# First full hand-synchronised Bass kernel for the block: layer norm, NVFP4 fake-quantised 3x3 convolution, second layer norm and a dense top-2 mixture of experts

A Trainium2 kernel in raw Bass, reviewed for correctness before it was run.

## The reference

~~~python
import numpy as np
import jax
import jax.numpy as jnp
def _softmax(x, axis=-1):
    return jax.nn.softmax(x, axis=axis)
def _gelu(x):
    return jax.nn.gelu(x, approximate=True)
def _silu(x):
    return jax.nn.silu(x)
def _sigmoid(x):
    return jax.nn.sigmoid(x)
def _layernorm(x, axis=-1, eps=1e-05):
    m = jnp.mean(x, axis=axis, keepdims=True)
    v = jnp.var(x, axis=axis, keepdims=True)
    return (x - m) / jnp.sqrt(v + eps)
def _scatter_add(tgt, idx, src, axis=0):
    return tgt.at[idx].add(src)
def _segment_sum(src, seg, n):
    return jax.ops.segment_sum(src, seg, n)
kernel_name = 'mk_metaformer_d1_conv_nchw256_r4_e2d788'
def setup_inputs(seed: int=0):
    np.random.seed(seed)
    _w = jnp.asarray
    def _rec_inputs():
        import jax
        import jax.numpy as jnp
        _gk = jax.random.key(seed)
        x = -0.000125 + 0.9999 * jax.random.normal(jax.random.fold_in(_gk, 1), (32, 64, 16, 16), jnp.float32)
        return x
    x = _rec_inputs()
    def _L0_conv_setup():
        import jax, jax.numpy as jnp
        import numpy as np
        _E2M1_GRID = np.array([0.0, 0.5, 1.0, 1.5, 2.0, 3.0, 4.0, 6.0], dtype=np.float32)
        _E2M1_MIDS = np.array([0.25, 0.75, 1.25, 1.75, 2.5, 3.5, 5.0], dtype=np.float32)
        _BLOCK = 16
        def fake_quant_nvfp4(t):
            shape = t.shape
            v = t.reshape(-1, _BLOCK)
            amax = jnp.max(jnp.abs(v), axis=-1, keepdims=True)
            exp = jnp.ceil(jnp.log2(jnp.maximum(amax, jnp.float32(1e-30)) / 6.0))
            scale = jnp.where(amax > 0, jnp.exp2(exp), jnp.float32(1.0))
            u = v / scale
            a = jnp.abs(u)
            grid = jnp.asarray(_E2M1_GRID, dtype=t.dtype)
            mids = jnp.asarray(_E2M1_MIDS, dtype=t.dtype)
            idx = jnp.digitize(a, mids)
            q = jnp.sign(u) * grid[idx]
            return (q * scale).reshape(shape)
        key = jax.random.key(seed)
        kx, kw = jax.random.split(key)
        x = jax.random.normal(kx, (32, 64, 16, 16), dtype=jnp.float32)
        w = jax.random.normal(kw, (64, 64, 3, 3), dtype=jnp.float32) * 0.05
        return {'x': x, 'w': w}
    _L0_conv_all = _L0_conv_setup()
    _L0_conv_in = {k: v for k, v in _L0_conv_all.items() if k in ('w',)}
    del _L0_conv_all
    def _L0_ffn_setup():
        import jax, jax.numpy as jnp
        import numpy as np
        B, T, D, H, E = (16, 1024, 64, 128, 8)
        key = jax.random.key(seed)
        ks = jax.random.split(key, 5)
        x = jax.random.normal(ks[0], (B, T, D), dtype=jnp.float32)
        gate_w = jax.random.normal(ks[1], (D, E), dtype=jnp.float32) * 0.02
        gate_b = jnp.zeros((E,), dtype=jnp.float32)
        W1 = jax.random.normal(ks[2], (E, D, H), dtype=jnp.float32) * 0.02
        b1 = jnp.zeros((E, H), dtype=jnp.float32)
        W2 = jax.random.normal(ks[3], (E, H, D), dtype=jnp.float32) * 0.02
        b2 = jnp.zeros((E, D), dtype=jnp.float32)
        return {'x': x, 'gate_w': gate_w, 'gate_b': gate_b, 'W1': W1, 'b1': b1, 'W2': W2, 'b2': b2}
    _L0_ffn_all = _L0_ffn_setup()
    _L0_ffn_in = {k: v for k, v in _L0_ffn_all.items() if k in ('gate_w', 'gate_b', 'W1', 'b1', 'W2', 'b2')}
    del _L0_ffn_all
    return {'x': x, 'L0_conv_w': _L0_conv_in['w'], 'L0_ffn_gate_w': _L0_ffn_in['gate_w'], 'L0_ffn_gate_b': _L0_ffn_in['gate_b'], 'L0_ffn_W1': _L0_ffn_in['W1'], 'L0_ffn_b1': _L0_ffn_in['b1'], 'L0_ffn_W2': _L0_ffn_in['W2'], 'L0_ffn_b2': _L0_ffn_in['b2']}
def reference(x, L0_conv_w, L0_ffn_gate_w, L0_ffn_gate_b, L0_ffn_W1, L0_ffn_b1, L0_ffn_W2, L0_ffn_b2):
    import jax
    import jax.numpy as jnp
    def _L0_conv_ref(x, w):
        import jax, jax.numpy as jnp
        import numpy as np
        _E2M1_GRID = np.array([0.0, 0.5, 1.0, 1.5, 2.0, 3.0, 4.0, 6.0], dtype=np.float32)
        _E2M1_MIDS = np.array([0.25, 0.75, 1.25, 1.75, 2.5, 3.5, 5.0], dtype=np.float32)
        _BLOCK = 16
        def fake_quant_nvfp4(t):
            shape = t.shape
            v = t.reshape(-1, _BLOCK)
            amax = jnp.max(jnp.abs(v), axis=-1, keepdims=True)
            exp = jnp.ceil(jnp.log2(jnp.maximum(amax, jnp.float32(1e-30)) / 6.0))
            scale = jnp.where(amax > 0, jnp.exp2(exp), jnp.float32(1.0))
            u = v / scale
            a = jnp.abs(u)
            grid = jnp.asarray(_E2M1_GRID, dtype=t.dtype)
            mids = jnp.asarray(_E2M1_MIDS, dtype=t.dtype)
            idx = jnp.digitize(a, mids)
            q = jnp.sign(u) * grid[idx]
            return (q * scale).reshape(shape)
        qx = fake_quant_nvfp4(x)
        qw = fake_quant_nvfp4(w)
        return jax.lax.conv_general_dilated(qx, qw, window_strides=(1, 1), padding=((1, 1), (1, 1)), dimension_numbers=('NCHW', 'OIHW', 'NCHW'))
    def _L0_ffn_ref(x, gate_w, gate_b, W1, b1, W2, b2):
        import jax, jax.numpy as jnp
        import numpy as np
        B, T, D, H, E = (16, 1024, 64, 128, 8)
        Bb, Tt, Dd = x.shape
        Ee = gate_w.shape[1]
        xf = x.reshape(-1, Dd)
        N = xf.shape[0]
        logits = xf @ gate_w + gate_b
        probs = jax.nn.softmax(logits, axis=-1)
        top2_vals, top2_idx = jax.lax.top_k(probs, 2)
        cw = jnp.zeros((N, Ee), dtype=xf.dtype).at[jnp.arange(N)[:, None], top2_idx].add(top2_vals)
        def step(acc, params):
            w1, bb1, w2, bb2, we = params
            h = jax.nn.gelu(xf @ w1 + bb1, approximate=False)
            y = h @ w2 + bb2
            return (acc + we[:, None] * y, None)
        out, _ = jax.lax.scan(step, jnp.zeros_like(xf), (W1, b1, W2, b2, cw.T))
        return out.reshape(Bb, Tt, Dd)
    def _gn(v, G=32, eps=1e-05):
        B_, C_, H_, W_ = v.shape
        g = v.reshape(B_, G, C_ // G, H_, W_)
        m = jnp.mean(g, axis=(2, 3, 4), keepdims=True)
        s = jnp.var(g, axis=(2, 3, 4), keepdims=True)
        return ((g - m) / jnp.sqrt(s + eps)).reshape(v.shape)
    def _ln_c(v, eps=1e-06):
        m = jnp.mean(v, axis=1, keepdims=True)
        s = jnp.var(v, axis=1, keepdims=True)
        return (v - m) / jnp.sqrt(s + eps)
    def _ln_t(v, eps=1e-05):
        m = jnp.mean(v, axis=-1, keepdims=True)
        s = jnp.var(v, axis=-1, keepdims=True)
        return (v - m) / jnp.sqrt(s + eps)
    def _to_tokens(v):
        B_, C_, H_, W_ = v.shape
        return v.reshape(B_, C_, H_ * W_).transpose(0, 2, 1)
    def _from_tokens(t, like):
        B_, C_, H_, W_ = like.shape
        return t.transpose(0, 2, 1).reshape(B_, C_, H_, W_)
    x = x + _L0_conv_ref(_ln_c(x), L0_conv_w)
    t = _to_tokens(x)
    t = t + _L0_ffn_ref(_ln_t(t), L0_ffn_gate_w, L0_ffn_gate_b, L0_ffn_W1, L0_ffn_b1, L0_ffn_W2, L0_ffn_b2)
    x = _from_tokens(t, x)
    return x
_drawn_inputs = setup_inputs
def setup_inputs(seed=0):
    import zlib
    import numpy as np
    out = dict(_drawn_inputs(seed))
    spreads = {'L0_ffn_gate_b': (0.0, 0.666), 'L0_ffn_b1': (0.0, 0.8), 'L0_ffn_b2': (0.0, 0.592)}
    factors = {'L0_ffn_gate_w': 5.115, 'L0_ffn_W1': 8.0, 'L0_ffn_W2': 8.0}
    for name, (base, spread) in spreads.items():
        noise = np.random.default_rng([zlib.crc32(name.encode()), seed]).standard_normal(out[name].shape)
        drawn = base * np.exp(spread * noise) if base else spread * noise
        out[name] = jnp.asarray(drawn.astype(out[name].dtype))
    for name, factor in factors.items():
        out[name] = (out[name] * factor).astype(out[name].dtype)
    return out
~~~

## The kernel

A first version; none has passed the check yet.

The kernel keeps all activations in SBUF as two images by 64 channels on 128 partitions and works through eight chunks of 512 columns, one PSUM bank per chunk. Centring and transposing are done together by a matmul against a centring matrix. Activations are quantised by a magic-number add and subtract, and the convolution is nine accumulating matmuls against block-diagonal tap weights built once on the chip. The expert layer splits tokens and weights into fp16 high and low halves, gates eight experts with broadcast top-2 weights, and pipelines first product, Gelu, weighting and second product over a ring of PSUM bank pairs. All ordering across engines is by explicit semaphores, with rolled loops on most engines.

~~~python
import concourse.bass as bass
from concourse import mybir
from contextlib import ExitStack
IMAGES, CH, SIDE = 32, 64, 16
PIX = SIDE * SIDE
EXPERTS, HIDDEN = 8, 128
TAPS = 9
PAIRS = IMAGES // 2
NCH = 8
COLS = PAIRS * PIX
W = COLS // NCH
TILES = W // 128
GROUPS = 2 * TILES
CTOK = GROUPS * 128
BLK = 16
PAD = SIDE + 2
HALF_IN = CH // 2
WBLK = HALF_IN * TAPS // BLK
LN1_EPS, LN2_EPS = 1e-6, 1e-5
UNITS = EXPERTS
P_RING = 4
H_PAIR = [0, 1, 2, 0, 1, 2, 0, 1]
G2_LAG = 2
EXP_MASK = 0x7F800000
MANT_TOP = 0x00400000
SIGN_BIT = -0x80000000
ABS_MASK = 0x7FFFFFFF
MAGIC = 1.5 * 2.0 ** 22
ONE_BITS_2 = 0x7F000000
BELOW_4_3 = 1.33333325386047363281
AMAX_FLOOR = 1e-30
WSCALE = 2.0 ** 13
E2M1_MIDS = (5.0, 3.5, 2.5, 1.75, 1.25, 0.75, 0.25)
def program(nc, x, conv_w, gate_w, gate_b, W1, b1, W2, b2, out):
    fp32, fp16, bf16 = mybir.dt.float32, mybir.dt.float16, mybir.dt.bfloat16
    i32, u32 = mybir.dt.int32, mybir.dt.uint32
    ALU, ACT, AX = mybir.AluOpType, mybir.ActivationFunctionType, mybir.AxisListType
    ds = bass.ds
    x_d = x.rearrange("(q r) c h w -> (r c) q (h w)", r=2)
    out_d = out.rearrange("(q r) c h w -> (r c) q (h w)", r=2)
    cw_d = conv_w.rearrange("o (f i) a b -> f o (i a b)", f=2)
    W1_d = W1.rearrange("e d h -> d e h")
    W2_d = W2.rearrange("e h d -> h e d")
    row_of = lambda v: v.rearrange("(a n) -> a n", a=1)
    ctx = ExitStack()
    with ctx:
        def sb(name, shape, dt=fp32):
            return ctx.enter_context(nc.sbuf_tensor(name, shape, dt))
        def sem(name):
            return ctx.enter_context(nc.semaphore(name))
        x_sb = sb("x_sb", [128, COLS])
        x2 = sb("x2", [128, COLS])
        work = sb("work", [128, COLS])
        p_sb = work[:, :].rearrange("p (k n) -> p k n", k=P_RING)
        xn = sb("xn", [128, COLS])
        qpad = sb("qpad", [128, PAIRS, PAD, PAD], bf16)
        hl = sb("hl", [128, NCH, GROUPS, 2, CH], fp16)
        xT = sb("xT", [128, NCH * CTOK], fp16)
        ssum = sb("ssum", [128, NCH, GROUPS])
        std = sb("std", [128, NCH, GROUPS])
        rstd = sb("rstd", [128, NCH, GROUPS])
        amax = sb("amax", [128, W // BLK])
        bscale = sb("bscale", [128, W // BLK])
        logit = sb("logit", [128, NCH, GROUPS, EXPERTS])
        lmax = sb("lmax", [128, NCH, GROUPS])
        ex = sb("ex", [128, NCH, GROUPS, EXPERTS])
        lcur = sb("lcur", [128, GROUPS, EXPERTS])
        top = sb("top", [128, GROUPS, 8])
        topi = sb("topi", [128, GROUPS, 8], u32)
        esum = sb("esum", [128, GROUPS])
        rsum = sb("rsum", [128, GROUPS])
        sel1 = sb("sel1", [128, GROUPS, EXPERTS])
        sel2 = sb("sel2", [128, GROUPS, EXPERTS])
        sel = sb("sel", [128, GROUPS, EXPERTS])
        picked = sb("picked", [128, GROUPS, EXPERTS])
        gate = sb("gate", [128, EXPERTS, GROUPS])
        gateT = sb("gateT", [EXPERTS * GROUPS, 128])
        gate8 = sb("gate8", [128, CTOK])
        grow = sb("grow", [1, EXPERTS * CTOK])
        gbc = sb("gbc", [128, EXPERTS, CTOK])
        o_sb = sb("o_sb", [128, 2, W])
        center = sb("center", [128, 128])
        identf = sb("identf", [128, 128])
        identh = sb("identh", [128, 128], fp16)
        stack_id = sb("stack_id", [128, CH], bf16)
        iota_i = sb("iota_i", [128, GROUPS, EXPERTS], i32)
        iota_e = sb("iota_e", [128, GROUPS, EXPERTS])
        eps1 = sb("eps1", [128, 1])
        eps2 = sb("eps2", [128, 1])
        NW = EXPERTS * HIDDEN
        w_raw = sb("w_raw", [128, NW + EXPERTS])
        scratch = gbc[:, :, :].rearrange("p e n -> p (e n)")
        w_sc = scratch[:, 0:NW + EXPERTS]
        w_hi = sb("w_hi", [128, NW + EXPERTS], fp16)
        w_lo = sb("w_lo", [128, NW + EXPERTS], fp16)
        w_amax = sb("w_amax", [128, EXPERTS + 1])
        w_gmax = sb("w_gmax", [128, EXPERTS + 1])
        w_pow = sb("w_pow", [128, EXPERTS + 1])
        w_inv = sb("w_inv", [128, EXPERTS + 1])
        w_back = sb("w_back", [128, EXPERTS + 1])
        w2_sb = sb("w2_sb", [128, EXPERTS, CH])
        b1_raw = sb("b1_raw", [EXPERTS, HIDDEN])
        b1_sb = sb("b1_sb", [128, EXPERTS])
        b2_sb = sb("b2_sb", [128, CH])
        gb_row = sb("gb_row", [1, EXPERTS])
        gb_sb = sb("gb_sb", [128, EXPERTS])
        cw = sb("cw", [128, HALF_IN * TAPS])
        CWN = HALF_IN * TAPS
        cw_u, cw_a, cw_n, cw_m = (scratch[:, 2 * NW + k * CWN:2 * NW + (k + 1) * CWN] for k in range(4))
        cw_max = sb("cw_max", [128, WBLK])
        cw_pow = sb("cw_pow", [128, WBLK])
        cw_inv = sb("cw_inv", [128, WBLK])
        cw_scale = sb("cw_scale", [128, WBLK])
        cw_x = sb("cw_x", [128, TAPS, 2, 2, HALF_IN], bf16)
        cw_bd = sb("cw_bd", [128, TAPS, 2, CH], bf16)
        ps = ctx.enter_context(nc.psum_tensor("ps", [128, 8 * W], fp32))
        ACC, SPARE = 6, 7
        x_in = [sem(f"x_in{c}") for c in range(NCH)]
        w_in = sem("w_in")
        cw_in = sem("cw_in")
        w2_in = sem("w2_in")
        b_in = sem("b_in")
        const_ready = sem("const_ready")
        pool_link = sem("pool_link")
        border_zero = sem("border_zero")
        waits_amax = sem("w_amax_ready")
        w_gmax_ready = sem("w_gmax_ready")
        w_inv_ready = sem("w_inv_ready")
        w_sc_ready = sem("w_sc_ready")
        w_hi_ready = sem("w_hi_ready")
        w_lo_ready = sem("w_lo_ready")
        gb_ready = sem("gb_ready")
        cwx_zero = sem("cwx_zero")
        cwx_ready = sem("cwx_ready")
        cwT_ready = sem("cwT_ready")
        cwbd_ready = sem("cwbd_ready")
        b1T_ready = sem("b1T_ready")
        b1_ready = sem("b1_ready")
        dve_link = sem("dve_link")
        cent1 = sem("cent1")
        sq1 = sem("sq1")
        ss1 = sem("ss1")
        std1 = sem("std1")
        xn1_ready = sem("xn1_ready")
        xnT_ready = sem("xnT_ready")
        magic_ready = sem("magic_ready")
        q_ready = sem("q_ready")
        conv_done = sem("conv_done")
        x2_ready = sem("x2_ready")
        cent2 = sem("cent2")
        sq2 = sem("sq2")
        ss2 = sem("ss2")
        std2 = sem("std2")
        xn2_ready = sem("xn2_ready")
        xh_ready = sem("xh_ready")
        xl_ready = sem("xl_ready")
        hlT_ready = sem("hlT_ready")
        xT_ready = sem("xT_ready")
        logits_done = sem("logits_done")
        z_ready = sem("z_ready")
        exp_ready = sem("exp_ready")
        gate_ready = sem("gate_ready")
        gateT_done = sem("gateT_done")
        gateT_ready = sem("gateT_ready")
        gate8_zero = sem("gate8_zero")
        grow_in = sem("grow_in")
        gate8_in = sem("gate8_in")
        gbc_ready = sem("gbc_ready")
        g1_done = sem("g1_done")
        gelu_done = sem("gelu_done")
        p_ready = sem("p_ready")
        g2_done = sem("g2_done")
        o_ready = sem("o_ready")
        o_stored = [sem("o_stored0"), sem("o_stored1")]
        block = ctx.enter_context(nc.Block())
        def bank(b, n=W):
            return ps[:, ds(b * W, n)]
        def by_group(ap):
            return ap.rearrange("p (g c) -> p g c", c=CH)
        @block.sync
        def _(sp):
            for c in range(NCH):
                sp.dma_start(x_sb[:, c * W:(c + 1) * W].rearrange("p (q n) -> p q n", n=PIX),
                             x_d[:, 2 * c:2 * c + 2, :]).then_inc(x_in[c], 16)
            def gate_rows(c):
                sp.wait_ge(gateT_ready, c + 1)
                if not (isinstance(c, int) and c == 0):
                    sp.wait_ge(gbc_ready, UNITS * c)
                sp.dma_start(grow[0:1, :], gateT[:, :]).then_inc(grow_in, 16)
                if not (isinstance(c, int) and c == 0):
                    sp.wait_ge(g2_done, UNITS * (c - 1) + 1)
                sp.dma_start(gate8[0:EXPERTS, :], gateT[:, :]).then_inc(gate8_in, 16)
            def store(c, slot):
                sp.wait_ge(o_ready, c + 1)
                sp.dma_start(out_d[:, ds(2 * c, 2), :],
                             o_sb[:, slot, :].rearrange("p (q n) -> p q n", n=PIX)).then_inc(o_stored[slot], 16)
            sp.wait_ge(gate8_zero, 1)
            gate_rows(0)
            gate_rows(1)
            with sp.Fori(0, (NCH - 2) // 2) as i:
                for s in range(2):
                    store(2 * i + s, s)
                    gate_rows(2 * i + s + 2)
            store(NCH - 2, 0)
            store(NCH - 1, 1)
            for s in range(2):
                sp.wait_ge(o_stored[s], 16 * (NCH // 2))
        @block.gpsimd
        def _(pool):
            count = [0]
            def link(ins):
                count[0] += 1
                ins.then_inc(pool_link, 1)
                pool.wait_ge(pool_link, count[0])
            pool.memset(center[:, :], 0.0)
            pool.memset(identf[:, :], 0.0)
            link(pool.memset(identh[:, :], 0.0))
            pool.memset(center[0:CH, 0:CH], -1.0 / CH)
            link(pool.memset(center[CH:128, CH:128], -1.0 / CH))
            diag = dict(compare_op=ALU.not_equal, base=0, pattern=[[-1, 128]], channel_multiplier=1)
            pool.affine_select(out=center[:, :], in_=center[:, :], fill=1.0 - 1.0 / CH, **diag).then_inc(const_ready, 1)
            pool.affine_select(out=identf[:, :], in_=identf[:, :], fill=1.0, **diag).then_inc(const_ready, 1)
            pool.affine_select(out=identh[:, :], in_=identh[:, :], fill=1.0, **diag).then_inc(const_ready, 1)
            link(pool.memset(stack_id[:, :], 0.0))
            link(pool.affine_select(out=stack_id[:, :], in_=stack_id[:, :], fill=1.0, compare_op=ALU.not_equal,
                                    base=0, pattern=[[-1, CH]], channel_multiplier=1))
            pool.affine_select(out=stack_id[:, :], in_=stack_id[:, :], fill=1.0, compare_op=ALU.not_equal,
                               base=-CH, pattern=[[-1, CH]], channel_multiplier=1).then_inc(const_ready, 1)
            pool.memset(eps1[:, :], LN1_EPS)
            pool.memset(eps2[:, :], LN2_EPS)
            link(pool.iota(iota_i[:, :, :], pattern=[[0, GROUPS], [1, EXPERTS]], base=0, channel_multiplier=0))
            pool.tensor_copy(iota_e[:, :, :], iota_i[:, :, :]).then_inc(const_ready, 1)
            pool.wait_ge(waits_amax, 1)
            pool.partition_all_reduce(w_gmax[:, :], w_amax[:, :], 128, bass.bass_isa.ReduceOp.max).then_inc(w_gmax_ready, 1)
            pool.memset(qpad[:, :, :, :].rearrange("p a b c -> p (a b c)").bitcast(fp32), 0.0).then_inc(border_zero, 1)
            pool.wait_ge(w_inv_ready, 1)
            pool.tensor_tensor(w_sc[:, 0:NW].rearrange("p (e h) -> p e h", e=EXPERTS),
                               w_raw[:, 0:NW].rearrange("p (e h) -> p e h", e=EXPERTS),
                               w_inv[:, 0:EXPERTS].unsqueeze(2).to_broadcast([128, EXPERTS, HIDDEN]), ALU.mult)
            pool.tensor_tensor(w_sc[:, NW:NW + EXPERTS], w_raw[:, NW:NW + EXPERTS],
                               w_inv[:, EXPERTS:EXPERTS + 1].to_broadcast([128, EXPERTS]), ALU.mult).then_inc(w_sc_ready, 1)
            pool.wait_ge(w_hi_ready, 1)
            pool.tensor_tensor(w_lo[:, :], w_sc[:, :], w_hi[:, :], ALU.subtract).then_inc(w_lo_ready, 1)
            pool.wait_ge(b_in, 64)
            pool.partition_broadcast(gb_sb[:, :], gb_row[0:1, :], 128).then_inc(gb_ready, 1)
            pool.wait_ge(border_zero, 1)
            with pool.Fori(0, NCH) as c:
                pool.wait_ge(magic_ready, c + 1)
                pool.tensor_tensor(qpad[:, ds(2 * c, 2), 1:SIDE + 1, 1:SIDE + 1],
                                   work[:, ds(c * W, W)].rearrange("p (q h w) -> p q h w", q=2, h=SIDE),
                                   xn[:, ds(c * W, W)].rearrange("p (q h w) -> p q h w", q=2, h=SIDE),
                                   ALU.subtract).then_inc(q_ready, 1)
            with pool.Fori(0, NCH) as c:
                pool.wait_ge(xh_ready, c + 1)
                pool.tensor_tensor(hl[:, ds(c, 1), :, 1, :].rearrange("p z (r t) c -> p (z t) r c", r=2),
                                   xn[:, ds(c * W, W)].rearrange("p (t r c) -> p t r c", r=2, c=CH),
                                   hl[:, ds(c, 1), :, 0, :].rearrange("p z (r t) c -> p (z t) r c", r=2),
                                   ALU.subtract).then_inc(xl_ready, 1)
            def broadcast_gates(c):
                pool.wait_ge(grow_in, 16 * (c + 1))
                for e in range(EXPERTS):
                    if not (isinstance(c, int) and c == 0):
                        pool.wait_ge(p_ready, UNITS * (c - 1) + e + 1)
                    pool.partition_broadcast(gbc[:, e, :], grow[0:1, e * CTOK:(e + 1) * CTOK], 128).then_inc(gbc_ready, 1)
            broadcast_gates(0)
            with pool.Fori(1, NCH) as c:
                broadcast_gates(c)
        @block.scalar
        def _(act):
            for half in range(2):
                act.dma_start(cw[half * CH:(half + 1) * CH, :], cw_d[half, :, :]).then_inc(cw_in, 16)
            for half in range(2):
                act.dma_start(w_raw[half * CH:(half + 1) * CH, 0:NW].rearrange("p (e h) -> p e h", e=EXPERTS),
                              W1_d).then_inc(w_in, 16)
                act.dma_start(w_raw[half * CH:(half + 1) * CH, NW:NW + EXPERTS], gate_w).then_inc(w_in, 16)
            act.dma_start(b1_raw[:, :], b1).then_inc(b_in, 16)
            act.dma_start(gb_row[0:1, :], row_of(gate_b)).then_inc(b_in, 16)
            act.wait_ge(gate8_zero, 2)
            act.dma_start(b2_sb[0:EXPERTS, :], b2).then_inc(b_in, 16)
            act.dma_start(w2_sb[:, :, :], W2_d).then_inc(b_in, 16)
            def square(c, centered, squared):
                act.wait_ge(centered, c + 1)
                act.activation(work[:, ds(c * W, W)], bank(c), ACT.Square).then_inc(squared, 1)
            def deviation(c, summed, eps, ready):
                act.wait_ge(summed, c + 1)
                act.activation(std[:, ds(c, 1), :], ssum[:, ds(c, 1), :], ACT.Sqrt, bias=eps[:, 0:1],
                               scale=1.0 / CH).then_inc(ready, 1)
            act.wait_ge(const_ready, 5)
            square(0, cent1, sq1)
            with act.Fori(1, NCH) as c:
                square(c, cent1, sq1)
                deviation(c - 1, ss1, eps1, std1)
            deviation(NCH - 1, ss1, eps1, std1)
            act.wait_ge(w_sc_ready, 1)
            act.activation(w_hi[:, :], w_sc[:, :], ACT.Copy).then_inc(w_hi_ready, 1)
            act.wait_ge(b1T_ready, 1)
            act.activation(b1_sb[:, :], ps[:, SPARE * W:SPARE * W + EXPERTS], ACT.Copy).then_inc(b1_ready, 1)
            act.wait_ge(cwT_ready, 1)
            act.wait_ge(cwx_zero, 1)
            for r in range(2):
                lanes = slice(r * CH, (r + 1) * CH)
                last = act.activation(cw_bd[lanes, :, r, :],
                                      ps[lanes, 5 * W:5 * W + TAPS * CH].rearrange("p (k o) -> p k o", k=TAPS), ACT.Copy)
                last.then_inc(cwbd_ready, 1)
            square(0, cent2, sq2)
            with act.Fori(1, NCH) as c:
                square(c, cent2, sq2)
                deviation(c - 1, ss2, eps2, std2)
            deviation(NCH - 1, ss2, eps2, std2)
            def high_half(c):
                act.wait_ge(xn2_ready, c + 1)
                act.activation(hl[:, ds(c, 1), :, 0, :].rearrange("p z (r t) c -> p (z t) r c", r=2),
                               xn[:, ds(c * W, W)].rearrange("p (t r c) -> p t r c", r=2, c=CH), ACT.Copy).then_inc(xh_ready, 1)
            def take_xT(c):
                act.wait_ge(hlT_ready, c + 1)
                act.activation(xT[:, ds(c * CTOK, CTOK)], ps[:, :].bitcast(fp16)[:, ds(c * CTOK, CTOK)], ACT.Copy).then_inc(xT_ready, 1)
            def exponential(c):
                act.wait_ge(z_ready, c + 1)
                act.activation(ex[:, ds(c, 1), :, :], ex[:, ds(c, 1), :, :], ACT.Exp).then_inc(exp_ready, 1)
            high_half(0)
            high_half(1)
            high_half(2)
            with act.Fori(3, NCH) as c:
                high_half(c)
                take_xT(c - 3)
            for c in range(NCH - 3, NCH):
                take_xT(c)
            with act.Fori(0, NCH) as c:
                exponential(c)
            def take_gateT(c):
                act.wait_ge(gateT_done, c + 1)
                if not (isinstance(c, int) and c == 0):
                    act.wait_ge(grow_in, 16 * c)
                    act.wait_ge(gate8_in, 16 * c)
                act.activation(gateT[:, :], ps[0:EXPERTS * GROUPS, SPARE * W:SPARE * W + 128], ACT.Copy).then_inc(gateT_ready, 1)
            def gelus(c, last=False):
                for u in range(UNITS):
                    act.wait_ge(g1_done, UNITS * c + u + 1)
                    h = bank(2 * H_PAIR[u], 2 * W)
                    act.activation(h, h, ACT.Gelu, bias=b1_sb[:, u:u + 1], scale=w_back[:, u:u + 1]).then_inc(gelu_done, 1)
                    if u == 5 and not last:
                        take_gateT(c + 1)
            take_gateT(0)
            with act.Fori(0, NCH - 1) as c:
                gelus(c)
            gelus(NCH - 1, last=True)
        @block.vector
        def _(dve):
            count = [0]
            base = [0]
            def link(ins):
                count[0] += 1
                ins.then_inc(dve_link, 1)
                dve.wait_ge(dve_link, base[0] + count[0])
            def loop(first, last, per, body):
                start = count[0]
                with dve.Fori(first, last) as c:
                    base[0], count[0] = (c - first) * per + start, 0
                    body(c)
                    assert count[0] == per, count[0]
                base[0], count[0] = 0, start + per * (last - first)
            dve.memset(cw_x[:, :, :, :, :].rearrange("p a b c d -> p (a b c d)").bitcast(fp32), 0.0)
            dve.memset(cw_bd[:, :, :, :].rearrange("p a b c -> p (a b c)").bitcast(fp32), 0.0).then_inc(cwx_zero, 1)
            dve.memset(gate8[:, :], 0.0).then_inc(gate8_zero, 1)
            dve.memset(b2_sb[:, :], 0.0).then_inc(gate8_zero, 1)
            dve.wait_ge(cw_in, 32)
            blocks = lambda t: t[:, :].rearrange("p (b k) -> p b k", k=BLK)
            wide = lambda t: t[:, :].unsqueeze(2).to_broadcast([128, WBLK, BLK])
            link(dve.tensor_reduce(cw_max[:, :], blocks(cw), AX.X, ALU.max, apply_absolute_value=True))
            link(dve.tensor_scalar(cw_max[:, :], cw_max[:, :], AMAX_FLOOR, BELOW_4_3, ALU.max, ALU.mult))
            link(dve.tensor_scalar(cw_pow[:, :].bitcast(i32), cw_max[:, :].bitcast(i32), EXP_MASK, None, ALU.bitwise_and))
            link(dve.tensor_scalar(cw_inv[:, :].bitcast(i32), cw_pow[:, :].bitcast(i32), -1.0, float(ONE_BITS_2), ALU.mult, ALU.add))
            dve.tensor_scalar(cw_scale[:, :], cw_pow[:, :], 0.125, None, ALU.mult)
            link(dve.tensor_scalar(cw_inv[:, :], cw_inv[:, :], 4.0, None, ALU.mult))
            link(dve.tensor_tensor(blocks(cw_u), blocks(cw), wide(cw_inv), ALU.mult))
            link(dve.tensor_scalar(cw_a[:, :].bitcast(i32), cw_u[:, :].bitcast(i32), ABS_MASK, None, ALU.bitwise_and))
            link(dve.tensor_scalar(cw_n[:, :], cw_a[:, :], E2M1_MIDS[0], 2.0, ALU.is_ge, ALU.mult))
            link(dve.scalar_tensor_tensor(cw_m[:, :], cw_a[:, :], E2M1_MIDS[1], cw_n[:, :], ALU.is_ge, ALU.add))
            link(dve.scalar_tensor_tensor(cw_n[:, :], cw_a[:, :], E2M1_MIDS[2], cw_m[:, :], ALU.is_ge, ALU.add))
            link(dve.tensor_scalar(cw_m[:, :], cw_n[:, :], 2.0, None, ALU.mult))
            src, dst = cw_m, cw_n
            for mid in E2M1_MIDS[3:]:
                link(dve.scalar_tensor_tensor(dst[:, :], cw_a[:, :], mid, src[:, :], ALU.is_ge, ALU.add))
                src, dst = dst, src
            dve.tensor_scalar(cw_u[:, :].bitcast(i32), cw_u[:, :].bitcast(i32), SIGN_BIT, None, ALU.bitwise_and)
            link(dve.tensor_scalar(blocks(cw_a), blocks(src), 1.0, None, ALU.mult))
            link(dve.tensor_tensor(blocks(dst), blocks(cw_a), wide(cw_scale), ALU.mult))
            link(dve.tensor_tensor(cw_a[:, :].bitcast(i32), dst[:, :].bitcast(i32), cw_u[:, :].bitcast(i32), ALU.bitwise_or))
            for half in range(2):
                lanes = slice(half * CH, (half + 1) * CH)
                for r in range(2):
                    last = dve.tensor_copy(cw_x[lanes, :, r, half, :],
                                           cw_a[lanes, :].rearrange("p (i k) -> p k i", k=TAPS))
            last.then_inc(cwx_ready, 1)
            dve.wait_ge(w_in, 64)
            dve.tensor_reduce(w_amax[:, 0:EXPERTS], w_raw[:, 0:NW].rearrange("p (e h) -> p e h", e=EXPERTS), AX.X,
                              ALU.max, apply_absolute_value=True)
            dve.tensor_reduce(w_amax[:, EXPERTS:EXPERTS + 1], w_raw[:, NW:NW + EXPERTS], AX.X,
                              ALU.max, apply_absolute_value=True).then_inc(waits_amax, 1)
            def wide_groups(t, c):
                return t[:, ds(c, 1), :].rearrange("p z g -> p (z g)").unsqueeze(2).to_broadcast([128, GROUPS, CH])
            def reduce_squares(c, squared, summed):
                dve.wait_ge(squared, c + 1)
                dve.tensor_reduce(ssum[:, ds(c, 1), :].rearrange("p z g -> p (z g)"),
                                  by_group(work[:, ds(c * W, W)]), AX.X, ALU.add).then_inc(summed, 1)
            def normalise(c, deviations, ready):
                dve.wait_ge(deviations, c + 1)
                link(dve.reciprocal(rstd[:, ds(c, 1), :], std[:, ds(c, 1), :]))
                dve.tensor_tensor(by_group(xn[:, ds(c * W, W)]), by_group(bank(c)), wide_groups(rstd, c),
                                  ALU.mult).then_inc(ready, 1)
            loop(0, NCH, 0, lambda c: reduce_squares(c, sq1, ss1))
            dve.wait_ge(w_gmax_ready, 1)
            link(dve.tensor_scalar(w_gmax[:, :], w_gmax[:, :], AMAX_FLOOR, None, ALU.max))
            link(dve.tensor_scalar(w_pow[:, :].bitcast(i32), w_gmax[:, :].bitcast(i32), EXP_MASK, None, ALU.bitwise_and))
            link(dve.tensor_scalar(w_inv[:, :].bitcast(i32), w_pow[:, :].bitcast(i32), -1.0, float(ONE_BITS_2), ALU.mult, ALU.add))
            dve.tensor_scalar(w_back[:, :], w_pow[:, :], 1.0 / WSCALE, None, ALU.mult)
            link(dve.tensor_scalar(w_inv[:, :], w_inv[:, :], WSCALE, None, ALU.mult))
            dve.engine_nop().then_inc(w_inv_ready, 1)
            loop(0, NCH, 1, lambda c: normalise(c, std1, xn1_ready))
            def magic(c):
                dve.wait_ge(xnT_ready, c + 1)
                blk = lambda a: a.rearrange("p (b k) -> p b k", k=BLK)
                cols = ds(c * W, W)
                m = xn[:, cols]
                link(dve.tensor_reduce(amax[:, :], blk(bank(c)), AX.X, ALU.max, apply_absolute_value=True))
                link(dve.tensor_scalar(amax[:, :], amax[:, :], AMAX_FLOOR, BELOW_4_3 * 2.0 ** 20, ALU.max, ALU.mult))
                link(dve.tensor_scalar(bscale[:, :].bitcast(i32), amax[:, :].bitcast(i32), EXP_MASK, MANT_TOP,
                                       ALU.bitwise_and, ALU.bitwise_or))
                link(dve.tensor_scalar(m.bitcast(i32), bank(c).bitcast(i32), EXP_MASK, None, ALU.bitwise_and))
                link(dve.scalar_tensor_tensor(blk(m), blk(m), MAGIC, bscale[:, :].unsqueeze(2).to_broadcast([128, W // BLK, BLK]),
                                              ALU.mult, ALU.max))
                dve.tensor_tensor(work[:, cols], bank(c), m, ALU.add).then_inc(magic_ready, 1)
            loop(0, NCH, 5, magic)
            def residual(c):
                dve.wait_ge(conv_done, c + 1)
                dve.tensor_tensor(x2[:, ds(c * W, W)], bank(c), x_sb[:, ds(c * W, W)], ALU.add).then_inc(x2_ready, 1)
            loop(0, NCH, 0, residual)
            loop(0, NCH, 0, lambda c: reduce_squares(c, sq2, ss2))
            loop(0, NCH, 1, lambda c: normalise(c, std2, xn2_ready))
            dve.wait_ge(gb_ready, 1)
            def shifted_logits(c):
                dve.wait_ge(logits_done, c + 1)
                l = logit[:, ds(c, 1), :, :].rearrange("p z g e -> p (z g) e")
                link(dve.scalar_tensor_tensor(l, ps[:, ds(c * W, GROUPS * EXPERTS)].rearrange("p (g e) -> p g e", e=EXPERTS),
                                              w_back[:, EXPERTS:EXPERTS + 1],
                                              gb_sb[:, :].unsqueeze(1).to_broadcast([128, GROUPS, EXPERTS]), ALU.mult, ALU.add))
                m = lmax[:, ds(c, 1), :].rearrange("p z g -> p (z g)")
                link(dve.tensor_reduce(m, l, AX.X, ALU.max))
                dve.tensor_tensor(ex[:, ds(c, 1), :, :].rearrange("p z g e -> p (z g) e"), l,
                                  m.unsqueeze(2).to_broadcast([128, GROUPS, EXPERTS]), ALU.subtract).then_inc(z_ready, 1)
            loop(0, NCH, 2, shifted_logits)
            def route_copy(c):
                link(dve.tensor_copy(lcur[:, :, :], logit[:, ds(c, 1), :, :].rearrange("p z g e -> p (z g) e")))
            def route_max(groups):
                for g in groups:
                    last = dve.max(top[:, g, :], lcur[:, g, :])
                link(last)
            def route_index(groups):
                for g in groups:
                    last = dve.max_index(topi[:, g, :], top[:, g, :], lcur[:, g, :])
                link(last)
            def route_gates(c):
                e = ex[:, ds(c, 1), :, :].rearrange("p z g e -> p (z g) e")
                wide_e = lambda a: a.to_broadcast([128, GROUPS, EXPERTS])
                dve.wait_ge(exp_ready, c + 1)
                dve.tensor_reduce(esum[:, :], e, AX.X, ALU.add)
                dve.tensor_tensor(sel1[:, :, :], iota_e[:, :, :], wide_e(topi[:, :, 0:1]), ALU.is_equal)
                link(dve.tensor_tensor(sel2[:, :, :], iota_e[:, :, :], wide_e(topi[:, :, 1:2]), ALU.is_equal))
                dve.reciprocal(rsum[:, :], esum[:, :])
                link(dve.tensor_tensor(sel[:, :, :], sel1[:, :, :], sel2[:, :, :], ALU.add))
                link(dve.tensor_tensor(picked[:, :, :], e, sel[:, :, :], ALU.mult))
                if not (isinstance(c, int) and c == 0):
                    dve.wait_ge(gateT_done, c)
                dve.tensor_tensor(gate[:, :, :].rearrange("p e g -> p g e"), picked[:, :, :],
                                  wide_e(rsum[:, :].unsqueeze(2)), ALU.mult).then_inc(gate_ready, 1)
            def weigh(c, u):
                n = UNITS * c + u
                dve.wait_ge(gelu_done, n + 1)
                dve.wait_ge(gbc_ready, n + 1)
                if not (isinstance(n, int) and n < P_RING):
                    dve.wait_ge(g2_done, n - P_RING + 1)
                dve.tensor_tensor(p_sb[:, u % P_RING, :], bank(2 * H_PAIR[u], 2 * W), gbc[:, u, :],
                                  ALU.mult).then_inc(p_ready, 1)
            def finish(c, slot, stored):
                dve.wait_ge(g2_done, UNITS * (c + 1))
                if stored is not None:
                    dve.wait_ge(o_stored[slot], stored)
                dve.tensor_tensor(o_sb[:, slot, :], bank(ACC), x2[:, ds(c * W, W)], ALU.add).then_inc(o_ready, 1)
            def ffn(c, slot_before, stored, route=True, first=False):
                for u in range(UNITS):
                    weigh(c, u)
                    if u == G2_LAG - 1 and not first:
                        finish(c - 1, slot_before, stored)
                    if route:
                        if u == 0:
                            route_copy(c + 1)
                            route_max(range(GROUPS))
                        if u == 2:
                            route_index(range(GROUPS))
                        if u == 3:
                            route_gates(c + 1)
            route_copy(0)
            route_max(range(GROUPS))
            route_index(range(GROUPS))
            route_gates(0)
            PER = 6
            ffn(0, None, None, first=True)
            ffn(1, 0, None)
            ffn(2, 1, None)
            start = count[0]
            with dve.Fori(1, (NCH - 2) // 2) as i:
                base[0], count[0] = (i - 1) * (2 * PER) + start, 0
                for s in range(2):
                    ffn(2 * i + 1 + s, s, 16 * i)
                assert count[0] == 2 * PER, count[0]
            base[0], count[0] = 0, start + 2 * PER * ((NCH - 2) // 2 - 1)
            ffn(NCH - 1, 0, 16 * (NCH // 2 - 1), route=False)
            finish(NCH - 1, 1, 16 * (NCH // 2 - 1))
        @block.tensor
        def _(pe):
            pe.wait_ge(const_ready, 5)
            def center_chunk(c, src, done):
                for t in range(TILES):
                    col = c * W + t * 128
                    last = pe.matmul(ps[:, col:col + 128], src[:, col:col + 128], center[:, :], start=True, stop=True)
                last.then_inc(done, 1)
            pe.wait_ge(b_in, 64)
            pe.transpose(ps[:, SPARE * W:SPARE * W + EXPERTS], b1_raw[:, :], identf[0:EXPERTS, 0:EXPERTS]).then_inc(b1T_ready, 1)
            pe.wait_ge(cwx_ready, 1)
            for k in range(TAPS):
                last = pe.matmul(ps[:, 5 * W + k * CH:5 * W + (k + 1) * CH],
                                 cw_x[:, k, :, :, :].rearrange("p a b c -> p (a b c)"), stack_id[:, :], start=True, stop=True)
            last.then_inc(cwT_ready, 1)
            for c in range(NCH):
                if c == 5:
                    pe.wait_ge(cwbd_ready, 2)
                    pe.wait_ge(b1_ready, 1)
                pe.wait_ge(x_in[c], 16)
                center_chunk(c, x_sb, cent1)
            for c in range(NCH):
                pe.wait_ge(xn1_ready, c + 1)
                for t in range(TILES):
                    col = c * W + t * 128
                    last = pe.transpose(ps[:, col:col + 128], xn[:, col:col + 128], identf[:, :])
                last.then_inc(xnT_ready, 1)
            with pe.Fori(0, NCH) as c:
                pe.wait_ge(q_ready, c + 1)
                for k in range(TAPS):
                    last = pe.matmul(bank(c), cw_bd[:, k, :, :].rearrange("p r o -> p (r o)"),
                                     qpad[:, ds(2 * c, 2), k // 3:k // 3 + SIDE, k % 3:k % 3 + SIDE],
                                     start=(k == 0), stop=(k == TAPS - 1))
                last.then_inc(conv_done, 1)
            for c in range(NCH):
                pe.wait_ge(x2_ready, c + 1)
                center_chunk(c, x2, cent2)
            def transpose_halves(c):
                pe.wait_ge(xl_ready, c + 1)
                for g in range(GROUPS):
                    col = c * CTOK + g * 128
                    last = pe.transpose(ps[:, :].bitcast(fp16)[:, col:col + 128],
                                        hl[:, c, g, :, :].rearrange("p z c -> p (z c)"), identh[:, :])
                last.then_inc(hlT_ready, 1)
            def logits(c):
                pe.wait_ge(xT_ready, c + 1)
                for g in range(GROUPS):
                    for wgt in (w_hi, w_lo):
                        last = pe.matmul(ps[:, c * W + g * EXPERTS:c * W + (g + 1) * EXPERTS],
                                         xT[:, c * CTOK + g * 128:c * CTOK + (g + 1) * 128], wgt[:, NW:NW + EXPERTS],
                                         start=(wgt is w_hi), stop=(wgt is w_lo))
                last.then_inc(logits_done, 1)
            pe.wait_ge(w_lo_ready, 1)
            for c in range(NCH):
                transpose_halves(c)
                if c >= 2:
                    logits(c - 2)
            logits(NCH - 2)
            logits(NCH - 1)
            def transpose_gates(c):
                pe.wait_ge(gate_ready, c + 1)
                if not (isinstance(c, int) and c == 0):
                    pe.wait_ge(gateT_ready, c)
                pe.transpose(ps[0:EXPERTS * GROUPS, SPARE * W:SPARE * W + 128],
                             gate[:, :, :].rearrange("p e g -> p (e g)"), identf[:, :]).then_inc(gateT_done, 1)
            def first_product(c, u):
                if isinstance(c, int) and c == 0:
                    if u < 3:
                        pe.wait_ge(z_ready, 2 * (u + 1))
                    else:
                        pe.wait_ge(p_ready, u - 2)
                elif u < 2:
                    pe.wait_ge(p_ready, UNITS * c - 1 + u)
                elif u > 2:
                    pe.wait_ge(p_ready, UNITS * c + u - 2)
                for w_half in (w_hi, w_lo):
                    for r in range(2):
                        last = pe.matmul(bank(2 * H_PAIR[u] + r), w_half[:, u * HIDDEN:(u + 1) * HIDDEN],
                                         xT[:, ds(c * CTOK + r * W, W)], start=(w_half is w_hi), stop=(w_half is w_lo))
                last.then_inc(g1_done, 1)
            def second_product(c, u):
                if u == 0:
                    pe.wait_ge(gate8_in, 16 * (c + 1))
                    if not (isinstance(c, int) and c == 0):
                        pe.wait_ge(o_ready, c)
                    for r in range(2):
                        pe.matmul(ps[r * CH:(r + 1) * CH, ACC * W:(ACC + 1) * W], b2_sb[:, :], gate8[:, r * W:(r + 1) * W],
                                  start=True, stop=False)
                pe.wait_ge(p_ready, UNITS * c + u + 1)
                for r in range(2):
                    last = pe.matmul(ps[r * CH:(r + 1) * CH, ACC * W:(ACC + 1) * W], w2_sb[:, u, :],
                                     p_sb[:, u % P_RING, r * W:(r + 1) * W], start=False, stop=(u == UNITS - 1))
                last.then_inc(g2_done, 1)
            def ffn(c, route=True, first=False):
                for u in range(UNITS):
                    first_product(c, u)
                    if u >= G2_LAG:
                        second_product(c, u - G2_LAG)
                    elif not first:
                        second_product(c - 1, u - G2_LAG + UNITS)
                    if u == 5 and route:
                        transpose_gates(c + 1)
            pe.wait_ge(z_ready, NCH)
            transpose_gates(0)
            ffn(0, first=True)
            with pe.Fori(1, NCH - 1) as c:
                ffn(c)
            ffn(NCH - 1, route=False)
            for u in range(UNITS - G2_LAG, UNITS):
                second_product(NCH - 1, u)
def kernel(x, L0_conv_w, L0_ffn_gate_w, L0_ffn_gate_b, L0_ffn_W1, L0_ffn_b1, L0_ffn_W2, L0_ffn_b2):
    import numpy as np
    import concourse.bacc as bacc
    from concourse import mybir as mb
    from concourse.bass_utils import run_bass_kernel_spmd
    nc = bacc.Bacc("TRN2", target_bir_lowering=False, num_devices=1)
    given = dict(x=x, conv_w=L0_conv_w, gate_w=L0_ffn_gate_w, gate_b=L0_ffn_gate_b,
                 W1=L0_ffn_W1, b1=L0_ffn_b1, W2=L0_ffn_W2, b2=L0_ffn_b2)
    arrays = {f"in_{k}": np.ascontiguousarray(v) for k, v in given.items()}
    aps = {k: nc.dram_tensor(f"in_{k}", arrays[f"in_{k}"].shape, mb.dt.from_np(arrays[f"in_{k}"].dtype),
                             kind="ExternalInput").ap() for k in given}
    out = nc.dram_tensor("out", arrays["in_x"].shape, mb.dt.float32, kind="ExternalOutput").ap()
    program(nc, out=out, **aps)
    result = run_bass_kernel_spmd(nc, [arrays], core_ids=[0])
    return result.results[0]["out"]
~~~

## The check

The check is the build for the chip, then a run in the instruction-level simulator with its race detector on. The run must end, and the outputs must be finite and agree with the reference within bounds. The ways it can end:

A. it passes
B. a data race: two accesses to the same memory (SBUF, PSUM or DRAM) that nothing orders, a PSUM bank conflict among them
C. a semaphore race: a wait that different increments can meet, or an increment or clear that is not ordered with a wait and can change what the wait sees
D. deadlock or hang: instructions wait on each other for ever, whether the build finds the cycle, the simulator stops, or the run times out
E. NaN or inf turns up in an output or on the way
F. wrong values: finite, but they differ from the reference by more than the check allows
G. a read of memory that was never written or still holds another tile's data, or an access out of bounds
H. the build refuses the kernel: no space, an operand or instruction that the hardware rules do not allow, or a check of the builder such as low-precision accumulation
I. the chip stops the program with an error

## The review, before the run

**Least trusted place: weight preparation in PSUM banks 5 to 7 against the first centring pass.**

The tensor queue transposes `b1` into bank 7 (`SPARE`). It then writes the conv taps to `ps[:, 5 * W + k * CH ...]`. Nine taps of 64 columns make 576 columns, so they fill bank 5 and 64 columns of bank 6. Centring later reuses these banks, and the code guards the reuse:

`if c == 5: pe.wait_ge(cwbd_ready, 2); pe.wait_ge(b1_ready, 1)`

TensorE therefore issues `center_chunk` 0 to 4, leaving `cent1` at 5, and stops until ScalarE has emptied the banks.

ScalarE's program order is:
- `square(0, cent1, sq1)`.
- A loop over c = 1..7 that calls `square(c, cent1, sq1)`, each waiting `cent1 >= c + 1`.
- `act.wait_ge(w_sc_ready, 1)` and the `w_hi` copy.
- `act.wait_ge(b1T_ready, 1)` and the `b1_sb` copy, which is the only increment of `b1_ready`.
- The two `cw_bd` copies, which are the only increments of `cwbd_ready`.

Trip c = 5 of the square loop waits for `cent1 >= 6`. TensorE will not issue chunk 5 until `cwbd_ready` is 2. That increment sits behind the loop in the same in-order queue. `cent1` stays at 5 and `cwbd_ready` at 0, so neither engine can move.

A second ring closes over the same point. Before the evacuations ScalarE also waits for `w_sc_ready`. That needs `w_inv_ready`, which VectorE raises only after `loop(0, NCH, 0, ... reduce_squares(c, sq1, ss1))` over all eight chunks. VectorE stops at `sq1 >= 6`. GpSimd stops at `w_inv_ready`, and SP at `gateT_ready`. No other instruction raises the missing semaphores.

**Before the stall, checked for an earlier failure**
- Constants: `const_ready` gets exactly 5 increments. Overlapping memsets and selects are separated by `link`.
- DMA counts: `w_in` 4×16 = 64, `cw_in` 32 and `b_in` 64 match their waits. Each `x_in[c]` is separate.
- `b2_sb` is zeroed before its DMA by `act.wait_ge(gate8_zero, 2)`. This closes no cycle, because VectorE raises it first.
- Conv weight quantisation: every dependent step is linked. The counts give 0,1,2,3,4,6,8,12 half units, scaled by `cw_scale` = scale/2. Sixteen-element blocks align, since 288 = 18×16.
- Early PSUM: ScalarE reads bank c after `cent1`, while TensorE writes later banks. No bank is shared unordered.

**Build**
- SBUF adds up to about 210,000 bytes per partition against about 212,800 usable. It is tight but fits.
- PSUM is exactly 16 KiB. Each matmul output stays in one bank; tap 8 starts exactly at bank 6.
- The merged views such as `"p z (r t) c -> p (z t) r c"` have z = 1. They are the likeliest builder complaint.

**After the stall, were it removed**
- The pair ring holds: u = 0 waits `p_ready >= 8c - 1`, u = 1 waits `8c`, and u ≥ 3 waits `8c + u - 2`, for pairs 0, 1, 2.
- `p_sb` has four slots guarded by `g2_done >= n - 3`.
- `gateT` reuse waits for `grow_in` and `gate8_in`. `grow` reuse waits for `gbc_ready >= 8c`. `o_sb` slots wait on `o_stored`.
- `w_sc` and `cw_*` alias `gbc`. The first broadcast follows `w_lo_ready` and `cwx_ready` through TensorE, so it is ordered.
- `link` counts agree: 5 for `magic`, 2 for `shifted_logits`, 6 per routed chunk.
- The magic constant gives steps of 0.5, 1 and 2 over the three E2M1 ranges. Only ties differ from the reference.

The ordering of one queue decides the outcome. Emptying banks 5 to 7 before `square(5, ...)`, without the `w_sc_ready` wait in front, would open the ring.

Chances: A 2%, B 2%, C 1%, D 89%, E 0.5%, F 1%, G 0.5%, H 3.5%, I 0.5%.

Forecast: D

## The result

The version deadlocked.

~~~text
DeadlockException: Deadlock detected!
simulate(): machine quiescent with 11 timeline(s) still parked — deadlock:
  core 0 I-1350: parked on SemWait { wait: SyncWait { sync_type: semaphore, id: 125, ant_name: Some("cwbd_ready"), wait_mode: sem_ge_imm, wait_value: Some(2), wait_reg: None }, receive_overhead_ns: 12 }
  core 0 I-164: parked on SemWait { wait: SyncWait { sync_type: semaphore, id: 117, ant_name: Some("w_inv_ready"), wait_mode: sem_ge_imm, wait_value: Some(1), wait_reg: None }, receive_overhead_ns: 35 }
  core 0 I-165: parked on DeviceAcquire { device: Engine { engine: Pool, component: WAIT_STAGE }, role: OTHER, parts: DeviceParts { mask: 65535, mode: 0 } }
  core 0 I-167: parked on DeviceAcquire { device: Engine { engine: Pool, component: WAIT_STAGE }, role: OTHER, parts: DeviceParts { mask: 65535, mode: 0 } }
  core 0 I-169: parked on DeviceAcquire { device: Engine { engine: Pool, component: WAIT_STAGE }, role: OTHER, parts: DeviceParts { mask: 65535, mode: 0 } }
  core 0 I-172: parked on DeviceAcquire { device: Engine { engine: Pool, component: WAIT_STAGE }, role: OTHER, parts: DeviceParts { mask: 65535, mode: 0 } }
  core 0 I-2024: parked on SemWait { wait: SyncWait { sync_type: semaphore, id: 129, ant_name: Some("cent1"), wait_mode: sem_ge_reg, wait_value: None, wait_reg: Some("Activation_tmp_307") }, receive_overhead_ns: 4 }
  core 0 I-2037: parked on SemWait { wait: SyncWait { sync_type: semaphore, id: 130, ant_name: Some("sq1"), wait_mode: sem_ge_reg, wait_value: None, wait_reg: Some("DVE_tmp_570") }, receive_overhead_ns: 11 }
  core 0 I-2080: parked on DeviceAcquire { device: Engine { engine: Pool, component: WAIT_STAGE }, role: OTHER, parts: DeviceParts { mask: 65535, mode: 0 } }
  core 0 I-62: parked on SemWait { wait: SyncWait { sync_type: semaphore, id: 153, ant_name: Some("gateT_ready"), wait_mode: sem_ge_imm, wait_value: Some(1), wait_reg: None }, receive_overhead_ns: 0 }
  Core 0: ACT waits for PE, PE waits for ACT.
  The program has branches, so an instruction said to be still to come may never run.
  Core 0: ACT is stuck at I-2024 (FusedRegOps, just before kernel.py:283): cent1 (Sem129) is 5 and must be >= 6. PE I-1354 (Matmult, kernel.py:525) would add 1, but comes 4 instructions after I-1350, where PE is stuck; 2 more instructions would add to it.
  Core 0: PE is stuck at I-1350 (EventSemaphore, just before kernel.py:525): cwbd_ready (Sem125) is 0 and must be >= 2. ACT I-341 (Activation, kernel.py:302) would add 1, but comes 12 instructions after I-2024, where ACT is stuck; 1 more instruction would add to it.
[cut]
~~~

## The repair

A later version passed the same check. Against the failing version:

~~~diff
--- before.py
+++ after.py
@@ -115,6 +115,8 @@
         cw_bd = sb("cw_bd", [128, TAPS, 2, CH], bf16)
         ps = ctx.enter_context(nc.psum_tensor("ps", [128, 8 * W], fp32))
         ACC, SPARE = 6, 7
+        CWT = (NCH - 2) * W
+        B1T = NCH * W - 128
         x_in = [sem(f"x_in{c}") for c in range(NCH)]
         w_in = sem("w_in")
         cw_in = sem("cw_in")
@@ -173,6 +175,19 @@
         o_ready = sem("o_ready")
         o_stored = [sem("o_stored0"), sem("o_stored1")]
         block = ctx.enter_context(nc.Block())
+        turn = {}
+        def wait_alone(eng, *waits):
+            held = []
+            for k, (_, v) in enumerate(waits):
+                if not isinstance(v, int):
+                    if (eng.engine, k) not in turn:
+                        turn[eng.engine, k] = eng.alloc_register(f"count{k}")
+                    eng.reg_mov(turn[eng.engine, k], v)
+                    v = turn[eng.engine, k]
+                held.append(v)
+            eng.wait_ge(const_ready, 5)
+            for (s, _), v in zip(waits, held):
+                eng.wait_ge(s, v)
         def bank(b, n=W):
             return ps[:, ds(b * W, n)]
         def by_group(ap):
@@ -183,15 +198,15 @@
                 sp.dma_start(x_sb[:, c * W:(c + 1) * W].rearrange("p (q n) -> p q n", n=PIX),
                              x_d[:, 2 * c:2 * c + 2, :]).then_inc(x_in[c], 16)
             def gate_rows(c):
-                sp.wait_ge(gateT_ready, c + 1)
+                wait_alone(sp, (gateT_ready, c + 1))
                 if not (isinstance(c, int) and c == 0):
-                    sp.wait_ge(gbc_ready, UNITS * c)
+                    wait_alone(sp, (gbc_ready, UNITS * c))
                 sp.dma_start(grow[0:1, :], gateT[:, :]).then_inc(grow_in, 16)
                 if not (isinstance(c, int) and c == 0):
-                    sp.wait_ge(g2_done, UNITS * (c - 1) + 1)
+                    wait_alone(sp, (g2_done, UNITS * (c - 1) + 1))
                 sp.dma_start(gate8[0:EXPERTS, :], gateT[:, :]).then_inc(gate8_in, 16)
             def store(c, slot):
-                sp.wait_ge(o_ready, c + 1)
+                wait_alone(sp, (o_ready, c + 1))
                 sp.dma_start(out_d[:, ds(2 * c, 2), :],
                              o_sb[:, slot, :].rearrange("p (q n) -> p q n", n=PIX)).then_inc(o_stored[slot], 16)
             sp.wait_ge(gate8_zero, 1)
@@ -260,7 +275,7 @@
                 pool.wait_ge(grow_in, 16 * (c + 1))
                 for e in range(EXPERTS):
                     if not (isinstance(c, int) and c == 0):
-                        pool.wait_ge(p_ready, UNITS * (c - 1) + e + 1)
+                        wait_alone(pool, (p_ready, UNITS * (c - 1) + e + 1))
                     pool.partition_broadcast(gbc[:, e, :], grow[0:1, e * CTOK:(e + 1) * CTOK], 128).then_inc(gbc_ready, 1)
             broadcast_gates(0)
             with pool.Fori(1, NCH) as c:
@@ -294,13 +309,13 @@
             act.wait_ge(w_sc_ready, 1)
             act.activation(w_hi[:, :], w_sc[:, :], ACT.Copy).then_inc(w_hi_ready, 1)
             act.wait_ge(b1T_ready, 1)
-            act.activation(b1_sb[:, :], ps[:, SPARE * W:SPARE * W + EXPERTS], ACT.Copy).then_inc(b1_ready, 1)
+            act.activation(b1_sb[:, :], ps[:, B1T:B1T + EXPERTS], ACT.Copy).then_inc(b1_ready, 1)
             act.wait_ge(cwT_ready, 1)
             act.wait_ge(cwx_zero, 1)
             for r in range(2):
                 lanes = slice(r * CH, (r + 1) * CH)
                 last = act.activation(cw_bd[lanes, :, r, :],
-                                      ps[lanes, 5 * W:5 * W + TAPS * CH].rearrange("p (k o) -> p k o", k=TAPS), ACT.Copy)
+                                      ps[lanes, CWT:CWT + TAPS * CH].rearrange("p (k o) -> p k o", k=TAPS), ACT.Copy)
                 last.then_inc(cwbd_ready, 1)
             square(0, cent2, sq2)
             with act.Fori(1, NCH) as c:
@@ -348,10 +363,13 @@
         def _(dve):
             count = [0]
             base = [0]
-            def link(ins):
+            def link(ins, stand=False):
                 count[0] += 1
                 ins.then_inc(dve_link, 1)
-                dve.wait_ge(dve_link, base[0] + count[0])
+                if stand:
+                    wait_alone(dve, (dve_link, base[0] + count[0]))
+                else:
+                    dve.wait_ge(dve_link, base[0] + count[0])
             def loop(first, last, per, body):
                 start = count[0]
                 with dve.Fori(first, last) as c:
@@ -450,11 +468,11 @@
                                   m.unsqueeze(2).to_broadcast([128, GROUPS, EXPERTS]), ALU.subtract).then_inc(z_ready, 1)
             loop(0, NCH, 2, shifted_logits)
             def route_copy(c):
-                link(dve.tensor_copy(lcur[:, :, :], logit[:, ds(c, 1), :, :].rearrange("p z g e -> p (z g) e")))
+                link(dve.tensor_copy(lcur[:, :, :], logit[:, ds(c, 1), :, :].rearrange("p z g e -> p (z g) e")), stand=True)
             def route_max(groups):
                 for g in groups:
                     last = dve.max(top[:, g, :], lcur[:, g, :])
-                link(last)
+                link(last, stand=True)
             def route_index(groups):
                 for g in groups:
                     last = dve.max_index(topi[:, g, :], top[:, g, :], lcur[:, g, :])
@@ -524,20 +542,22 @@
                     col = c * W + t * 128
                     last = pe.matmul(ps[:, col:col + 128], src[:, col:col + 128], center[:, :], start=True, stop=True)
                 last.then_inc(done, 1)
-            pe.wait_ge(b_in, 64)
-            pe.transpose(ps[:, SPARE * W:SPARE * W + EXPERTS], b1_raw[:, :], identf[0:EXPERTS, 0:EXPERTS]).then_inc(b1T_ready, 1)
-            pe.wait_ge(cwx_ready, 1)
-            for k in range(TAPS):
-                last = pe.matmul(ps[:, 5 * W + k * CH:5 * W + (k + 1) * CH],
-                                 cw_x[:, k, :, :, :].rearrange("p a b c -> p (a b c)"), stack_id[:, :], start=True, stop=True)
-            last.then_inc(cwT_ready, 1)
             for c in range(NCH):
-                if c == 5:
-                    pe.wait_ge(cwbd_ready, 2)
-                    pe.wait_ge(b1_ready, 1)
                 pe.wait_ge(x_in[c], 16)
                 center_chunk(c, x_sb, cent1)
             for c in range(NCH):
+                if c == NCH - 2:
+                    pe.wait_ge(xn1_ready, NCH)
+                    pe.wait_ge(cwx_ready, 1)
+                    for k in range(TAPS):
+                        last = pe.matmul(ps[:, CWT + k * CH:CWT + (k + 1) * CH],
+                                         cw_x[:, k, :, :, :].rearrange("p a b c -> p (a b c)"), stack_id[:, :],
+                                         start=True, stop=True)
+                    last.then_inc(cwT_ready, 1)
+                    pe.wait_ge(b_in, 64)
+                    pe.transpose(ps[:, B1T:B1T + EXPERTS], b1_raw[:, :], identf[0:EXPERTS, 0:EXPERTS]).then_inc(b1T_ready, 1)
+                    pe.wait_ge(cwbd_ready, 2)
+                    pe.wait_ge(b1_ready, 1)
                 pe.wait_ge(xn1_ready, c + 1)
                 for t in range(TILES):
                     col = c * W + t * 128
@@ -576,9 +596,10 @@
             logits(NCH - 2)
             logits(NCH - 1)
             def transpose_gates(c):
-                pe.wait_ge(gate_ready, c + 1)
-                if not (isinstance(c, int) and c == 0):
-                    pe.wait_ge(gateT_ready, c)
+                if isinstance(c, int) and c == 0:
+                    pe.wait_ge(gate_ready, 1)
+                else:
+                    wait_alone(pe, (gate_ready, c + 1), (gateT_ready, c))
                 pe.transpose(ps[0:EXPERTS * GROUPS, SPARE * W:SPARE * W + 128],
                              gate[:, :, :].rearrange("p e g -> p (e g)"), identf[:, :]).then_inc(gateT_done, 1)
             def first_product(c, u):
~~~

## Which parts matter

Each of these was run through the same check:

- only the part of the repair at lines 118 to 176 (from `x_in = [sem(f"x_in{c}") for c in range(NCH)]`) of the failing version: deadlocked, as before
- the repair without its part at lines 186 to 263 (from `sp.wait_ge(gateT_ready, c + 1)`) of the failing version: passed the check
- the repair without its part at lines 297 to 303 (from `act.activation(b1_sb[:, :], ps[:, SPARE * W:SPARE * W + EXPERTS], ACT.`) of the failing version: failed with a data race ("PsumBankConflict: PSUM bank conflict (core 0): DVE READ(ps) and the earlier Activation READ(ps) both use PSUM bank 5, partitions 0-31, and nothing orders them: the earlier instruction is Activation instruction #29 and engine DVE is only synchronized with Activation instructions through #26. Two engines may not access one 2048-byte PSUM bank within the same 32-partition quadrant at the same time, reads included and whether or not their bytes overlap (here partitions 0-63 on Activation and 0-127 on DVE): the bank is one single-ported RAM per partition and ")
- the repair without its part at lines 457 to 537 (from `link(last)`) of the failing version: deadlocked, as before
- the repair without its part at lines 541 to 581 (from `pe.wait_ge(xn1_ready, c + 1)`) of the failing version: deadlocked, as before

## Why

**The lines.** On TensorE the preparation comes first. The queue transposes `b1` into bank 7 and writes nine tap transposes from `5 * W`. It then runs the first centring loop, in which these two waits stand before `center_chunk(5, ...)`:

`if c == 5: pe.wait_ge(cwbd_ready, 2)` and `pe.wait_ge(b1_ready, 1)`

On ScalarE, after its DMAs, comes `square(0, cent1, sq1)`, then the loop `with act.Fori(1, NCH) as c: square(c, cent1, sq1)`. After the loop stand `act.wait_ge(w_sc_ready, 1)`, the `b1_sb` copy and the two `cw_bd` copies. Those copies hold the only increments of `b1_ready` and `cwbd_ready`.

**The arithmetic.** TensorE finishes chunks 0 to 4, so `cent1` is 5, and stops at `cwbd_ready`. ScalarE needs `cent1 >= c + 1`, so trip c = 5 needs 6. The tool reports exactly this: `cent1 (Sem129) is 5 and must be >= 6` and `cwbd_ready (Sem125) is 0 and must be >= 2`. Each engine's missing increment lies further down the other's queue, at PE I-1354 and ACT I-341.

The other stalls follow. VectorE is parked on `sq1`, so it never reaches `w_inv_ready`. GpSimd is parked on `w_inv_ready`, and SP on `gateT_ready`.

By the code there is a second ring. The `cw_bd` copies also stand behind `w_sc_ready`, which needs `w_inv_ready`, which VectorE raises only after all eight squares.

**What cures it.** The repair deletes the early preparation and the two waits at c == 5. All eight centring chunks then run, and ScalarE's first pass can end.

The same work reappears in the transpose loop at `if c == NCH - 2`, behind `pe.wait_ge(xn1_ready, NCH)`. By then all eight banks have been normalised. ScalarE needs nothing more from TensorE's first centring, and `w_sc_ready` can be met. The waits on `cwbd_ready` and `b1_ready` are still there, at a point where ScalarE can reach their increments. This is a cure of the order.

**What the partial runs show.**
- Without the part at lines 457 to 537, which holds the deletion, the kernel deadlocked.
- Without the part at lines 541 to 581, which holds the insertion, it also deadlocked. By the code nothing then raises `b1T_ready` or `cwT_ready`, so that would be a different stall. Its message is not shown.
- Without the part at lines 297 to 303 the deadlock was gone, but a bank conflict came up between `DVE READ(ps)` and `Activation READ(ps)` on bank 5. ScalarE's reads must follow the results to `CWT` and `B1T`. `CWT` is column 3072, so the taps end at 3648; `B1T` is column 3968. Both lie in banks 6 and 7, which are not transposed until the copies are done. Banks 0 to 5 are already being read by VectorE in `magic`. By the code the old `b1` address would also have read tap 8; the conflict was found first.
- The definitions at lines 118 to 176 alone left the deadlock. The repair needs `CWT` and `B1T`, but they move nothing by themselves.
- Without the part at lines 186 to 263, the `wait_alone` calls on SP and GpSimd, the check passed. They have nothing to do with the fault.

**Not settled.** The `stand=True` change in `route_max` and the `wait_alone` in `transpose_gates` ran only together with needed parts. Only the run with lines 118 to 176 alone, which deadlocked, leaves out the changes to `link` and `route_copy`. All of them take effect later in their queues than the stall, so they cannot have removed it. Whether the rest of the kernel needs them is not run.

A smaller change that by the code would open both rings, not run: move the `b1_sb` and `cw_bd` copies on ScalarE in front of `square(0, cent1, sq1)`, and so in front of `w_sc_ready` too.

## On a chip

Yes. The run would hang until the execute times out, because two queues that keep program order each wait for a semaphore increment further down the other. The Trainium skill's page "Debugging Trainium Hangs" names unsatisfiable semaphore waits as a cause of hangs, and the order of the two queues is in the code; no chip run is shown.

## The review in hindsight

The review named the fault, the lines and the letter. The deciding step was to write out ScalarE's program order beside TensorE's and put numbers on one semaphore: chunks 0 to 4 leave `cent1` at 5, while trip c = 5 waits for 6. It then checked that `cwbd_ready` has no other source than the copies behind that loop.

Its account of the other engines agrees with the tool: VectorE parked on `sq1`, GpSimd on `w_inv_ready`, SP on `gateT_ready`. The second ring through `w_sc_ready` is not in the tool's message as far as it is printed, but the code bears it out. It matters for the fix, since copies moved ahead of the squares must also pass that wait.

The list under "After the stall, were it removed" was not tested by the failing run. The repaired version passed, but with waits altered on VectorE and TensorE that no run isolates, so those findings are neither refuted nor fully confirmed. The remedy in the review's closing paragraph is likewise not run.

## What to carry to other kernels

When PSUM banks are lent to set-up work before a main pass, find where the engine that empties them does so in its own queue. If that copy stands behind a loop that needs the whole main pass, a guard in the middle of the pass can never be met. Count the semaphore at the guard and at the other engine's next wait, and follow every wait that stands in front of the releasing copy. When such work is moved, move its readers to the new banks as well, and check who else is reading there: even two reads of one bank and quadrant by different engines conflict when nothing orders them, as the run without lines 297 to 303 showed.
